# Two-layer forward pass: gated scan, expert mixture, latent attention, feed-forward

A Trainium2 kernel in Tile, and a series of changes to it. Each change is traced through the code, then its result is given.

Sixteen sequences of 512 rows stay resident in SBUF as `xs[b]`, and each part but the closing feed-forward, which writes to `ot`, adds its result back into them. In the first layer `stage1` normalises on VectorE and GpSimd, then convolves and forms the gate on TensorE and ScalarE, `stage2` runs 32 scans per sequence on VectorE and sums them in PSUM by identity matmuls, and `stage3` projects and scores the experts; `stage3(b - 1)` and `stage1(b + 1)` are issued inside the steps of `stage2(b)`. The expert pass, a causal latent attention with key rows on partitions, and a gated feed-forward follow, each with work and PSUM pools that are opened for that phase and closed after it. Tags with two or four slots let neighbouring steps or sequences overlap, and semaphores derived from each tile's writes and reads order the engines.

## The inputs

The reference program's inputs, by name, type and shape:

~~~text
L0_attn_x: float32 [16, 512, 128]
L0_attn_W_in: float32 [512, 128]
L0_attn_conv_w: float32 [256, 1, 4]
L0_attn_conv_b: float32 [256]
L0_attn_A_log: float32 [256, 16]
L0_attn_D: float32 [256]
L0_attn_W_out: float32 [128, 256]
L0_ffn_Wp: float32 [128, 128]
L0_ffn_bp: float32 [128]
L0_ffn_We: float32 [8, 128, 128]
L0_ffn_be: float32 [8, 128]
L0_ffn_Vg: float32 [8, 128, 64]
L1_attn_W_DQ: float32 [128, 32]
L1_attn_W_UQ: float32 [32, 128]
L1_attn_W_QR: float32 [32, 64]
L1_attn_W_DKV: float32 [128, 32]
L1_attn_W_UK: float32 [32, 128]
L1_attn_W_UV: float32 [32, 128]
L1_attn_W_KR: float32 [128, 4]
L1_attn_W_O: float32 [128, 128]
L1_ffn_w1_w: float32 [512, 128]
L1_ffn_w1_s: float32 [512]
L1_ffn_w2_w: float32 [512, 128]
L1_ffn_w2_s: float32 [512]
L1_ffn_h1_w: float32 [512, 512]
L1_ffn_h1_s: float32 [512]
L1_ffn_h2_w: float32 [512, 512]
L1_ffn_h2_s: float32 [512]
L1_ffn_w3_w: float32 [128, 512]
L1_ffn_w3_s: float32 [128]
~~~

## The kernel

This version passes the check below.

~~~python
import math
from contextlib import ExitStack
import concourse.bass as bass
import concourse.tile as tile
from concourse import mybir, bass_isa
from concourse.masks import make_identity
from concourse._compat import with_exitstack
F32 = mybir.dt.float32
AF = mybir.ActivationFunctionType
ALU = mybir.AluOpType
AX = mybir.AxisListType
PSUM = bass.MemoryType.PSUM
P = 128
NB = 16
S = 512
NT = S // P
DM = 128
NS = 16
NK = 4
NE = 8
NG = 4
NH = 16
DH = 8
EPS = 1e-5
RSQ = 1.0 / math.sqrt(12.0)
@with_exitstack
def kernel_body(
    ctx: ExitStack,
    tc: tile.TileContext,
    x: bass.AP,
    w_in: bass.AP,
    conv_row: bass.AP,
    ssm_vec: bass.AP,
    w_out: bass.AP,
    vgt: bass.AP,
    wexp: bass.AP,
    bexp: bass.AP,
    w_lat: bass.AP,
    w_q: bass.AP,
    w_k: bass.AP,
    sel: bass.AP,
    w_uv: bass.AP,
    w_o: bass.AP,
    tab_k: bass.AP,
    tab_q: bass.AP,
    w12: bass.AP,
    h1: bass.AP,
    h2: bass.AP,
    w3: bass.AP,
    ffn_vec: bass.AP,
    s3_row: bass.AP,
    out: bass.AP,
):
    nc = tc.nc
    xr = x.rearrange("(b t p) d -> b p t d", p=P, t=NT)
    outr = out.rearrange("(b t p) d -> b p t d", p=P, t=NT)
    const = ctx.enter_context(tc.tile_pool(name="const", bufs=1))
    persist = ctx.enter_context(tc.tile_pool(name="persist", bufs=1))
    ln = ctx.enter_context(tc.tile_pool(name="ln", bufs=2))
    def load(src, eng, name, shape=None, at=0, pool=const):
        t = pool.tile(list(shape or src.shape), F32, tag=name, name=name)
        n = src.shape[0]
        eng.dma_start(out=t[at : at + n], in_=src)
        return t
    xs = []
    for b in range(NB):
        xt = persist.tile([P, NT, DM], F32, tag=f"x{b}", name=f"x{b}")
        xs.append(xt)
    nc.sync.dma_start(out=xs[0], in_=xr[0])
    win_sb = load(w_in, nc.sync, "win_sb")
    cvw_sb = const.tile([P, NK, 256], F32, tag="cvw_sb", name="cvw_sb")
    nc.gpsimd.dma_start(
        out=cvw_sb.rearrange("p k c -> p (k c)"), in_=conv_row.partition_broadcast(P)
    )
    sv_sb = load(ssm_vec, nc.sync, "sv_sb")
    wout_sb = load(w_out, nc.sync, "wout_sb")
    vgt_sb = load(vgt, nc.sync, "vgt_sb")
    for b in range(1, NB):
        nc.sync.dma_start(out=xs[b], in_=xr[b])
    ident = const.tile([P, P], F32, tag="ident", name="ident")
    make_identity(nc, ident)
    mhalf = const.tile([P, NT], F32, tag="mhalf", name="mhalf")
    nc.gpsimd.memset(mhalf, -0.5)
    wexp_sb = load(wexp, nc.gpsimd, "wexp_sb")
    bexp_sb = load(bexp, nc.gpsimd, "bexp_sb")
    wlat_sb = load(w_lat, nc.gpsimd, "wlat_sb")
    wq_sb = load(w_q, nc.gpsimd, "wq_sb", [96, w_q.shape[1]], at=64)
    wk_sb = load(w_k, nc.gpsimd, "wk_sb")
    sel_sb = load(sel, nc.gpsimd, "sel_sb")
    wuv_sb = load(w_uv, nc.gpsimd, "wuv_sb")
    wo_sb = load(w_o, nc.gpsimd, "wo_sb")
    tabk_sb = load(tab_k, nc.gpsimd, "tabk_sb")
    tabq_sb = load(tab_q, nc.gpsimd, "tabq_sb")
    def layernorm_t(xt, psum, name):
        st = ln.tile([P, NT, 6], F32, tag="st", name=f"st_{name}")
        mv = ln.tile([P, NT, 2], F32, tag="mv", name=f"mv_{name}")
        for t in range(NT):
            nc.vector.bn_stats(st[:, t, :], xt[:, t, :])
        for t in range(NT):
            nc.vector.bn_aggr(mv[:, t, :], st[:, t, :])
        ve = ln.tile([P, NT], F32, tag="ve", name=f"ve_{name}")
        nc.vector.tensor_scalar_add(ve, mv[:, :, 1], EPS)
        rstd = ln.tile([P, NT], F32, tag="rstd", name=f"rstd_{name}")
        nc.gpsimd.tensor_tensor(rstd, ve, mhalf, ALU.pow)
        xn = ln.tile([P, NT, DM], F32, tag="xn", name=f"xn_{name}")
        for t in range(NT):
            nc.vector.tensor_scalar(
                xn[:, t, :], xt[:, t, :], mv[:, t, 0:1], rstd[:, t : t + 1],
                ALU.subtract, ALU.mult,
            )
        ps = psum.tile([P, S], F32, tag="msc", name=f"lnT_{name}")
        for t in range(NT):
            nc.tensor.transpose(ps[:, t * P : (t + 1) * P], xn[:, t, :], ident)
        return ps
    rw = []
    wn = []
    top1 = []
    waug = persist.tile([P, NB * NT, NE + 1], F32, tag="waug", name="waug")
    nc.gpsimd.memset(waug[:, :, NE : NE + 1], 1.0)
    rmax = persist.tile([P, NB // NG], F32, tag="rmax", name="rmax")
    ltri = const.tile([P, NE, NE], F32, tag="ltri", name="ltri")
    nc.gpsimd.memset(ltri, 0.0)
    for e in range(1, NE):
        nc.gpsimd.memset(ltri[:, e, 0:e], 1.0)
    with ExitStack() as xn2_scope:
        xn2p = xn2_scope.enter_context(tc.tile_pool(name="xn2p", bufs=1))
        xn2T = [None] * NB
        gate = xn2_scope.enter_context(tc.tile_pool(name="gate", bufs=2))
        with ExitStack() as sa:
            wk1 = sa.enter_context(tc.tile_pool(name="wk1", bufs=1))
            work = sa.enter_context(tc.tile_pool(name="work", bufs=2))
            scan = sa.enter_context(tc.tile_pool(name="scan", bufs=4))
            psum = sa.enter_context(tc.tile_pool(name="psA", bufs=2, space=PSUM))
            wcv = wk1.tile([P, NK, 256], F32, tag="wcv", name="wcv")
            for k in range(NK):
                nc.vector.tensor_mul(wcv[:, k, :], cvw_sb[:, k, :], win_sb[:, 0:256])
            cb = sv_sb[:, 0:2]
            dd = sv_sb[:, 2:4]
            na = wk1.tile([P, 2 * NS], F32, tag="na", name="na")
            nc.scalar.activation(na, sv_sb[:, 4 : 4 + 2 * NS], AF.Exp)
            nc.vector.tensor_scalar_mul(na, na, -1.0)
            mres = wk1.tile([P, NE, DM], F32, tag="mres", name="mres")
            for e in range(NE):
                pm = psum.tile([P, DM], F32, tag="msc", name=f"pm{e}")
                nc.tensor.matmul(pm, vgt_sb[:, e, :], vgt_sb[:, e, :], start=True, stop=True)
                nc.vector.tensor_sub(mres[:, e, :], ident, pm)
            def stage1(b):
                ps = layernorm_t(xs[b], psum, f"a{b}")
                xnT = work.tile([P, S + NK - 1], F32, tag="xnT", name=f"xnT{b}")
                nc.gpsimd.memset(xnT[:, 0 : NK - 1], 0.0)
                nc.scalar.copy(xnT[:, NK - 1 :], ps)
                xc = work.tile([P, 2, S], F32, tag="xc", name=f"xc{b}")
                sres = work.tile([P, 2, S], F32, tag="sres", name=f"sres{b}")
                for h in range(2):
                    pc = psum.tile([P, S], F32, tag="cv", name=f"pc{b}_{h}")
                    for k in range(NK):
                        nc.tensor.matmul(
                            pc, wcv[:, k, h * P : (h + 1) * P], xnT[:, k : k + S],
                            start=(k == 0), stop=(k == NK - 1),
                        )
                    nc.scalar.activation(xc[:, h, :], pc, AF.Silu, bias=cb[:, h : h + 1])
                for h in range(2):
                    pr = psum.tile([P, S], F32, tag="cv", name=f"pr{b}_{h}")
                    nc.tensor.matmul(
                        pr, win_sb[:, (2 + h) * P : (3 + h) * P], xnT[:, NK - 1 :],
                        start=True, stop=True,
                    )
                    nc.scalar.activation(sres[:, h, :], pr, AF.Silu)
                ex = work.tile([P, 2, S], F32, tag="ex", name=f"ex{b}")
                nc.scalar.activation(ex, xc, AF.Exp, scale=-1.0)
                nc.scalar.activation(ex, ex, AF.Ln, bias=1.0)
                delta = ex
                nc.gpsimd.tensor_add(delta, ex, xc)
                bx = work.tile([P, 2, S], F32, tag="bx", name=f"bx{b}")
                nc.gpsimd.tensor_mul(bx, xc, xc)
                return xc, sres, delta, bx
            def stage2(b, s1):
                xc, sres, delta, bx = s1
                for h in range(2):
                    ys = psum.tile([P, S], F32, tag="ys", name=f"ys{b}_{h}")
                    for n in range(NS):
                        at = scan.tile([P, S], F32, tag="at", name=f"at{b}_{h}_{n}")
                        nc.scalar.activation(
                            at, delta[:, h, :], AF.Exp,
                            scale=na[:, h * NS + n : h * NS + n + 1],
                        )
                        ht = scan.tile([P, S], F32, tag="ht", name=f"ht{b}_{h}_{n}")
                        nc.vector.tensor_tensor_scan(
                            ht, at, bx[:, h, :], 0.0, ALU.mult, ALU.add
                        )
                        nc.tensor.matmul(ys, ident, ht, start=(n == 0), stop=(n == NS - 1))
                        yield
                    nc.vector.tensor_mul(sres[:, h, :], ys, sres[:, h, :])
                    nc.vector.scalar_tensor_tensor(
                        sres[:, h, :], sres[:, h, :], dd[:, h : h + 1], xc[:, h, :],
                        ALU.add, ALU.mult,
                    )
            n2 = [None]
            def stage3(b, y):
                po = psum.tile([P, NT, DM], F32, tag="msc", name=f"po{b}")
                for t in range(NT):
                    for h in range(2):
                        nc.tensor.matmul(
                            po[:, t, :], y[:, h, t * P : (t + 1) * P], wout_sb[:, h, :],
                            start=(h == 0), stop=(h == 1),
                        )
                nc.vector.tensor_add(xs[b], po, xs[b])
                ps = layernorm_t(xs[b], psum, f"b{b}")
                xn2 = xn2p.tile([P, S], F32, tag=f"xn2_{b}", name=f"xn2_{b}")
                nc.scalar.copy(xn2, ps)
                xn2T[b] = xn2
                if b % NG == 0:
                    n2[0] = gate.tile([P, NG * NT, NE], F32, tag="n2", name=f"n2_{b}")
                for t in range(NT):
                    pg = psum.tile([P, NE, DM], F32, tag="pg", name=f"pg{b}_{t}", bufs=1)
                    for q in range(2):
                        nc.tensor.matmul(
                            pg[:, 4 * q : 4 * q + 4, :], xn2[:, t * P : (t + 1) * P],
                            mres[:, 4 * q : 4 * q + 4, :], start=True, stop=True,
                        )
                    sq = work.tile([P, NE, DM], F32, tag="sq", name=f"sq{b}_{t}")
                    nc.scalar.activation(sq, pg, AF.Square)
                    nc.vector.tensor_reduce(
                        n2[0][:, (b % NG) * NT + t, :], sq, AX.X, ALU.add
                    )
                if b % NG == NG - 1:
                    route(b // NG, n2[0])
            def route(g, nn):
                G = NG * NT
                sh3 = [P, G, NE]
                nrm = gate.tile(sh3, F32, tag="nrm", name=f"nrm{g}")
                nc.scalar.activation(nrm, nn, AF.Sqrt)
                mn = gate.tile([P, G], F32, tag="mn", name=f"mn{g}")
                nc.vector.tensor_reduce(mn, nrm, AX.X, ALU.min)
                nc.vector.tensor_sub(nrm, nrm, mn.unsqueeze(2).to_broadcast(sh3))
                nc.scalar.activation(nrm, nrm, AF.Exp, scale=-1.0)
                sm = gate.tile([P, G], F32, tag="sm", name=f"sm{g}")
                nc.vector.tensor_reduce(sm, nrm, AX.X, ALU.add)
                nc.vector.reciprocal(sm, sm)
                r = gate.tile(sh3, F32, tag="r", name=f"r{g}")
                nc.vector.tensor_mul(r, nrm, sm.unsqueeze(2).to_broadcast(sh3))
                nc.vector.tensor_reduce(rmax[:, g : g + 1], r, AX.XY, ALU.max)
                sh4 = [P, G, NE, NE]
                rj = r.unsqueeze(2).to_broadcast(sh4)
                re = r.unsqueeze(3).to_broadcast(sh4)
                eq = gate.tile(sh4, F32, tag="eq", name=f"eq{g}", bufs=1)
                gt = gate.tile(sh4, F32, tag="gt", name=f"gt{g}", bufs=1)
                nc.vector.tensor_tensor(eq, rj, re, ALU.is_equal)
                nc.vector.tensor_tensor(gt, rj, re, ALU.is_gt)
                nc.vector.tensor_mul(
                    eq.rearrange("p g e j -> p g (e j)"),
                    eq.rearrange("p g e j -> p g (e j)"),
                    ltri.rearrange("p e j -> p (e j)").unsqueeze(1).to_broadcast([P, G, NE * NE]),
                )
                nc.vector.tensor_add(gt, gt, eq)
                rank = gate.tile(sh3, F32, tag="rank", name=f"rank{g}")
                nc.vector.tensor_reduce(rank, gt, AX.X, ALU.add)
                w = persist.tile(sh3, F32, tag=f"w{g}", name=f"w{g}")
                nc.vector.scalar_tensor_tensor(w, r, 1.0 / NE, r, ALU.is_gt, ALU.mult)
                nc.vector.scalar_tensor_tensor(w, rank, 1.5, w, ALU.is_lt, ALU.mult)
                sw = gate.tile([P, G], F32, tag="sw", name=f"sw{g}")
                nc.vector.tensor_reduce(sw, w, AX.X, ALU.add)
                nc.vector.scalar_tensor_tensor(sw, sw, 0.0, sw, ALU.is_equal, ALU.add)
                nc.vector.reciprocal(sw, sw)
                nc.vector.tensor_mul(w, w, sw.unsqueeze(2).to_broadcast(sh3))
                t1 = persist.tile(sh3, F32, tag=f"t1_{g}", name=f"t1_{g}")
                nc.vector.tensor_single_scalar(t1, rank, 0.5, ALU.is_lt)
                wn.append(w)
                top1.append(t1)
            cur = stage1(0)
            prev = None
            for b in range(NB):
                nxt = None
                for i, _ in enumerate(stage2(b, cur)):
                    if i == 2 and prev is not None:
                        stage3(b - 1, prev)
                    if i == 14 and b + 1 < NB:
                        nxt = stage1(b + 1)
                prev = cur[1]
                cur = nxt
            stage3(NB - 1, prev)
        gm = gate.tile([P, 1], F32, tag="gm", name="gm", bufs=1)
        nc.vector.tensor_reduce(gm, rmax, AX.X, ALU.max)
        gall = gate.tile([P, 1], F32, tag="gall", name="gall", bufs=1)
        nc.gpsimd.partition_all_reduce(gall, gm, P, bass_isa.ReduceOp.max)
        none = gate.tile([P, 1], F32, tag="none", name="none", bufs=1)
        nc.vector.tensor_single_scalar(none, gall, 1.0 / NE, ALU.is_le)
        for g in range(NB // NG):
            nc.vector.scalar_tensor_tensor(
                waug[:, g * NG * NT : (g + 1) * NG * NT, 0:NE], top1[g], none, wn[g],
                ALU.mult, ALU.add,
            )
        with ExitStack() as sb:
            work = sb.enter_context(tc.tile_pool(name="workB", bufs=2))
            psum = sb.enter_context(tc.tile_pool(name="psB", bufs=2, space=PSUM))
            for b in range(NB):
                pw = psum.tile([NE + 1, NT, P], F32, tag="msc", name=f"pw{b}")
                for t in range(NT):
                    nc.tensor.transpose(pw[:, t, :], waug[:, b * NT + t, :], ident)
                wT = work.tile([NE + 1, NT, P], F32, tag="wT", name=f"wT{b}")
                nc.scalar.copy(wT, pw)
                for t in range(NT):
                    lhs = xn2T[b][:, t * P : (t + 1) * P]
                    pp = psum.tile([P, DM], F32, tag="pp", name=f"pp{b}_{t}")
                    nc.tensor.matmul(pp, lhs, wexp_sb[:, 0:DM], start=True, stop=False)
                    nc.tensor.matmul(pp, wT[:, t, :], bexp_sb, start=False, stop=True)
                    pe = psum.tile([P, NE, DM], F32, tag="pe", name=f"pe{b}_{t}")
                    for q in range(2):
                        nc.tensor.matmul(
                            pe[:, 4 * q : 4 * q + 4, :], lhs,
                            wexp_sb[:, DM * (1 + 4 * q) : DM * (5 + 4 * q)],
                            start=True, stop=True,
                        )
                    xt = xs[b][:, t, :]
                    nc.vector.tensor_add(xt, pp, xt)
                    for e in range(NE):
                        nc.vector.scalar_tensor_tensor(
                            xt, pe[:, e, :], waug[:, b * NT + t, e : e + 1], xt,
                            ALU.mult, ALU.add,
                        )
    ffnw = ctx.enter_context(tc.tile_pool(name="ffnw", bufs=1))
    w12_sb = load(w12, nc.sync, "w12_sb", pool=ffnw)
    h1_sb = load(h1, nc.sync, "h1_sb", pool=ffnw)
    h2_sb = load(h2, nc.sync, "h2_sb", pool=ffnw)
    w3_sb = load(w3, nc.sync, "w3_sb", pool=ffnw)
    fv_sb = load(ffn_vec, nc.sync, "fv_sb", pool=ffnw)
    s3_sb = ffnw.tile([P, DM], F32, tag="s3_sb", name="s3_sb")
    nc.gpsimd.dma_start(out=s3_sb, in_=s3_row.partition_broadcast(P))
    with ExitStack() as sc:
        work = sc.enter_context(tc.tile_pool(name="workC", bufs=2))
        esb = sc.enter_context(tc.tile_pool(name="esb", bufs=4))
        psum = sc.enter_context(tc.tile_pool(name="psC", bufs=1, space=PSUM))
        cmask2 = work.tile([P, 2, P], F32, tag="cmask2", name="cmask2", bufs=1)
        nc.gpsimd.memset(cmask2, 1.0)
        nc.gpsimd.affine_select(
            out=cmask2, in_=cmask2, pattern=[[0, 2], [1, P]], compare_op=ALU.is_ge,
            fill=0.0, base=0, channel_multiplier=-1,
        )
        NV = DH + 1
        vts = []
        for i in range(2):
            v = work.tile([P, NT, NH, NV], F32, tag=f"v{i}", name=f"v{i}", bufs=1)
            nc.gpsimd.memset(v[:, :, :, DH:NV], 1.0)
            vts.append(v)
        def project(b, got):
            ps = layernorm_t(xs[b], psum, f"c{b}")
            xT = work.tile([P, S], F32, tag="xT", name=f"xT{b}")
            nc.scalar.copy(xT, ps)
            yield
            pl = psum.tile([96, S], F32, tag="msc", name=f"pl{b}")
            nc.tensor.matmul(pl, wlat_sb, xT, start=True, stop=True)
            cc = work.tile([96, S], F32, tag="cc", name=f"cc{b}")
            nc.vector.tensor_mul(cc, pl, tabk_sb)
            yield
            pq = psum.tile([P, S], F32, tag="msc", name=f"pq{b}")
            nc.tensor.matmul(pq, wq_sb[64:96, 0:P], cc[64:96, :], start=True, stop=True)
            qr = work.tile([P, S], F32, tag="qr", name=f"qr{b}")
            nc.vector.tensor_mul(qr, pq, tabq_sb)
            yield
            v = vts[b % 2]
            pv = psum.tile([P, NT, NH, DH], F32, tag="msc", name=f"pv{b}")
            for t in range(NT):
                nc.tensor.matmul(
                    pv[:, t, :, :], cc[0:32, t * P : (t + 1) * P], wuv_sb,
                    start=True, stop=True,
                )
            nc.scalar.copy(
                v.rearrange("p t h d -> p (t h) d")[:, :, 0:DH],
                pv.rearrange("p t h d -> p (t h) d"),
            )
            yield
            qT = work.tile([P, 4, S], F32, tag="qT", name=f"qT{b}")
            kT = work.tile([P, 4, S], F32, tag="kT", name=f"kT{b}")
            got.extend([qT, kT, v])
            for g in range(4):
                pq = psum.tile([P, S], F32, tag="msc", name=f"pqg{b}_{g}")
                nc.tensor.matmul(
                    pq, wq_sb[64:96, (1 + g) * P : (2 + g) * P], cc[64:96, :],
                    start=True, stop=False,
                )
                nc.tensor.matmul(
                    pq, sel_sb[:, g * P : (g + 1) * P], qr, start=False, stop=True
                )
                nc.scalar.copy(qT[:, g, :], pq)
                yield
                pk = psum.tile([P, S], F32, tag="msc", name=f"pkg{b}_{g}")
                nc.tensor.matmul(
                    pk, wk_sb[:, g * P : (g + 1) * P], cc[0:40, :], start=True, stop=True
                )
                nc.vector.tensor_copy(kT[:, g, :], pk)
                yield
        OFF = [0, 512, 1024, 896]
        NCOL = 1280
        def attend(b, got, nextp):
            qT, kT, v = got
            attn = work.tile([P, NT, DM], F32, tag="attn", name=f"attn{b}")
            for hh in range(2):
                av = psum.tile([P, NT, DH, NV], F32, tag="av", name=f"av{b}_{hh}")
                for pr in range(4):
                    heads = [8 * hh + 2 * pr, 8 * hh + 2 * pr + 1]
                    pss = [
                        psum.tile([P, 3 * S], F32, tag="sc", name=f"sc{b}_{h}", bufs=2)
                        for h in heads
                    ]
                    for j in range(NT):
                        for h, ps in zip(heads, pss):
                            g, r = h // 4, 32 * (h % 4)
                            nc.tensor.matmul(
                                ps[:, OFF[j] : OFF[j] + S - j * P],
                                kT[r : r + 32, g, j * P : (j + 1) * P],
                                qT[r : r + 32, g, j * P :],
                                start=True, stop=True, tile_position=(r, 0),
                            )
                    es = []
                    for h, ps in zip(heads, pss):
                        e = esb.tile([P, NCOL], F32, tag="e", name=f"e{b}_{h}")
                        nc.vector.tensor_scalar(
                            e, ps[:, 0:NCOL], 80.0, -80.0, ALU.min, ALU.max
                        )
                        nc.scalar.activation(e, e, AF.Exp, scale=RSQ)
                        for lo, step in ((0, S), (896, P)):
                            d = e[:, lo : lo + 2 * step].rearrange("p (a c) -> p a c", c=step)
                            nc.gpsimd.tensor_mul(d[:, :, 0:P], d[:, :, 0:P], cmask2)
                        es.append(e)
                    for h, e in zip(heads, es):
                        for i in range(NT):
                            for j in range(i + 1):
                                at = OFF[j] + (i - j) * P
                                nc.tensor.matmul(
                                    av[:, i, h - 8 * hh, :], e[:, at : at + P], v[:, j, h, :],
                                    start=(j == 0), stop=(j == i),
                                )
                    for _ in range(2):
                        next(nextp, None)
                rs = work.tile([P, NT, DH], F32, tag="rs", name=f"rs{b}_{hh}")
                nc.vector.reciprocal(rs, av[:, :, :, DH])
                nc.vector.tensor_mul(
                    attn.rearrange("p t (h d) -> p t h d", d=DH)[:, :, 8 * hh : 8 * hh + 8, :],
                    av[:, :, :, 0:DH],
                    rs.unsqueeze(3).to_broadcast([P, NT, DH, DH]),
                )
            for _ in nextp:
                pass
            pt = psum.tile([P, S], F32, tag="msc", name=f"pt{b}")
            for t in range(NT):
                nc.tensor.transpose(pt[:, t * P : (t + 1) * P], attn[:, t, :], ident)
            aT = work.tile([P, S], F32, tag="aT", name=f"aT{b}")
            nc.scalar.copy(aT, pt)
            po = psum.tile([P, NT, DM], F32, tag="msc", name=f"poc{b}")
            for t in range(NT):
                nc.tensor.matmul(
                    po[:, t, :], aT[:, t * P : (t + 1) * P], wo_sb, start=True, stop=True
                )
            nc.vector.tensor_add(xs[b], po, xs[b])
        got = []
        for _ in project(0, got):
            pass
        for b in range(NB):
            ngot = []
            nextp = project(b + 1, ngot) if b + 1 < NB else iter(())
            attend(b, got, nextp)
            got = ngot
    with ExitStack() as sd:
        wk1 = sd.enter_context(tc.tile_pool(name="wkD", bufs=1))
        work = sd.enter_context(tc.tile_pool(name="workD", bufs=2))
        psum = sd.enter_context(tc.tile_pool(name="psD", bufs=2, space=PSUM))
        w3s = wk1.tile([P, 4, DM], F32, tag="w3s", name="w3s")
        nc.vector.tensor_mul(w3s, w3_sb, s3_sb.unsqueeze(1).to_broadcast([P, 4, DM]))
        def vec(i, m):
            return fv_sb[:, 4 * i + m : 4 * i + m + 1]
        for b in range(NB):
            ps = layernorm_t(xs[b], psum, f"d{b}")
            xT = work.tile([P, S], F32, tag="xT", name=f"xTd{b}")
            nc.vector.tensor_copy(xT, ps)
            hin = work.tile([P, 4, S], F32, tag="hin", name=f"hin{b}")
            for m in range(4):
                p1 = psum.tile([P, S], F32, tag="mm", name=f"p1_{b}_{m}", bufs=5)
                nc.tensor.matmul(
                    p1, w12_sb[:, m * P : (m + 1) * P], xT, start=True, stop=True
                )
                p2 = psum.tile([P, S], F32, tag="mm", name=f"p2_{b}_{m}", bufs=5)
                nc.tensor.matmul(
                    p2, w12_sb[:, 512 + m * P : 512 + (m + 1) * P], xT, start=True, stop=True
                )
                sg = work.tile([P, S], F32, tag="sg", name=f"sg{b}_{m}")
                nc.scalar.activation(sg, p1, AF.Silu, scale=vec(0, m))
                nc.vector.scalar_tensor_tensor(
                    hin[:, m, :], p2, vec(1, m), sg, ALU.mult, ALU.mult
                )
            for li, wsb in ((2, h1_sb), (3, h2_sb)):
                hout = work.tile([P, 4, S], F32, tag=f"h{li}", name=f"h{li}_{b}")
                for m in range(4):
                    pm = psum.tile([P, S], F32, tag="mm", name=f"pm{li}_{b}_{m}", bufs=5)
                    for k in range(4):
                        nc.tensor.matmul(
                            pm, wsb[:, k, m * P : (m + 1) * P], hin[:, k, :],
                            start=(k == 0), stop=(k == 3),
                        )
                    nc.scalar.activation(hout[:, m, :], pm, AF.Gelu, scale=vec(li, m))
                hin = hout
            po = psum.tile([P, NT, DM], F32, tag="po", name=f"pod{b}", bufs=1)
            for t in range(NT):
                for k in range(4):
                    nc.tensor.matmul(
                        po[:, t, :], hin[:, k, t * P : (t + 1) * P], w3s[:, k, :],
                        start=(k == 0), stop=(k == 3),
                    )
            ot = work.tile([P, NT, DM], F32, tag="ot", name=f"ot{b}")
            nc.vector.tensor_add(ot, po, xs[b])
            nc.sync.dma_start(out=outr[b], in_=ot)
def _rope_tables():
    import numpy as np
    inv = (np.float32(10000.0) ** (-np.arange(0, 4, 2, dtype=np.float32) / np.float32(4))).astype(np.float32)
    ang = (np.arange(S, dtype=np.float32)[:, None] * inv).astype(np.float32).astype(np.float64)
    cos = np.repeat(np.cos(ang).T, 2, axis=0)
    sin = np.repeat(np.sin(ang).T, 2, axis=0)
    sin[0::2] = -sin[0::2]
    return cos.astype(np.float32), sin.astype(np.float32)
def _layout(i):
    import numpy as np
    f = np.float32
    swap = [1, 0, 3, 2]
    cos, sin = _rope_tables()
    a = {}
    a["x"] = i["L0_attn_x"].reshape(NB * S, DM)
    a["w_in"] = i["L0_attn_W_in"].T
    a["conv_row"] = i["L0_attn_conv_w"][:, 0, :].T.reshape(NK * 256)
    a["ssm_vec"] = np.concatenate(
        [
            i["L0_attn_conv_b"].reshape(2, P).T,
            i["L0_attn_D"].reshape(2, P).T,
            i["L0_attn_A_log"].reshape(2, P, NS).transpose(1, 0, 2).reshape(P, 2 * NS),
        ],
        axis=1,
    )
    a["w_out"] = i["L0_attn_W_out"].T.reshape(2, P, DM).transpose(1, 0, 2)
    a["vgt"] = i["L0_ffn_Vg"].transpose(2, 0, 1)
    a["wexp"] = np.concatenate(
        [i["L0_ffn_Wp"].T, i["L0_ffn_We"].transpose(2, 0, 1).reshape(DM, NE * DM)], axis=1
    )
    a["bexp"] = np.concatenate([i["L0_ffn_be"], i["L0_ffn_bp"][None]], axis=0)
    kr = i["L1_attn_W_KR"]
    lat = np.zeros((DM, 96), f)
    lat[:, 0:32] = i["L1_attn_W_DKV"]
    lat[:, 32:36] = kr
    lat[:, 36:40] = kr[:, swap]
    lat[:, 64:96] = i["L1_attn_W_DQ"]
    a["w_lat"] = lat
    qr = i["L1_attn_W_QR"].reshape(32, NH, 4)
    uq = i["L1_attn_W_UQ"].reshape(32, 4, 4, DH)
    uk = i["L1_attn_W_UK"].reshape(32, 4, 4, DH)
    wq = np.zeros((32, 5, P), f)
    wq[:, 0, 0:64] = qr.reshape(32, 64)
    wq[:, 0, 64:128] = qr[:, :, swap].reshape(32, 64)
    wq[:, 1:].reshape(32, 4, 4, 32)[:, :, :, 0:DH] = uq
    wk = np.zeros((40, 4, 4, 32), f)
    wk[0:32, :, :, 0:DH] = uk
    sel = np.zeros((P, 4, 4, 32), f)
    for d in range(4):
        wk[32 + d, :, :, DH + d] = 1.0
        wk[36 + d, :, :, DH + d] = 1.0
        for h in range(NH):
            sel[4 * h + d, h // 4, h % 4, DH + d] = 1.0
            sel[64 + 4 * h + d, h // 4, h % 4, DH + d] = 1.0
    a["w_q"] = wq.reshape(32, 5 * P)
    a["w_k"] = wk.reshape(40, 4 * P)
    a["sel"] = sel.reshape(P, 4 * P)
    a["w_uv"] = i["L1_attn_W_UV"]
    a["w_o"] = i["L1_attn_W_O"]
    tk = np.zeros((96, S), f)
    tk[0:32] = 1.0
    tk[32:36] = cos
    tk[36:40] = sin
    tk[64:96] = 1.0
    a["tab_k"] = tk
    a["tab_q"] = np.concatenate([np.tile(cos, (NH, 1)), np.tile(sin, (NH, 1))], axis=0)
    a["w12"] = np.concatenate([i["L1_ffn_w1_w"].T, i["L1_ffn_w2_w"].T], axis=1)
    a["h1"] = i["L1_ffn_h1_w"].T.reshape(4, P, 512).transpose(1, 0, 2)
    a["h2"] = i["L1_ffn_h2_w"].T.reshape(4, P, 512).transpose(1, 0, 2)
    a["w3"] = i["L1_ffn_w3_w"].T.reshape(4, P, DM).transpose(1, 0, 2)
    a["ffn_vec"] = np.concatenate(
        [i[f"L1_ffn_{n}_s"].reshape(4, P).T for n in ("w1", "w2", "h1", "h2")], axis=1
    )
    a["s3_row"] = i["L1_ffn_w3_s"]
    return {k: np.ascontiguousarray(v) for k, v in a.items()}
def kernel(**inputs):
    import numpy as _np
    import concourse.bacc as _bacc
    import concourse.tile as _tile
    from concourse import mybir as _mybir
    from concourse.bass_utils import run_bass_kernel_spmd as _run
    nc = _bacc.Bacc("TRN2", target_bir_lowering=False, num_devices=1)
    arrays, args = {}, []
    for name, a in _layout({k: _np.asarray(v) for k, v in inputs.items()}).items():
        arrays[f"in_{name}_dram"] = a
        args.append(nc.dram_tensor(f"in_{name}_dram", a.shape, _mybir.dt.from_np(a.dtype), kind="ExternalInput").ap())
    args.append(nc.dram_tensor("out_0_dram", (NB * S, DM), F32, kind="ExternalOutput").ap())
    with _tile.TileContext(nc) as tc:
        kernel_body(tc, *args)
    r = _run(nc, [arrays], core_ids=[0])
    return r.results[0]["out_0_dram"].reshape(NB, S, DM)
~~~

## The check

Each version is built for the chip and then run in the instruction-level simulator with its race detector on. The run must end, and the outputs must be finite and agree with the reference within bounds. A version can fail by a data race (a PSUM bank conflict among them), a semaphore race, a deadlock, NaN or inf, wrong values, a read of memory that it has not written, or a refusal by the build. The simulator fills memory that was never written with NaN and refuses most reads of bytes that still belong to an earlier tile. Tile gives a tile its slot at its first write; tiles of one tag take their slots in the order in which the code first writes them, while other ready work may be reordered; a deadlock over slots is found when the kernel is built.

## Change 1, to the kernel above

~~~diff
--- before.py
+++ after.py
@@ -23,6 +23,8 @@
 DH = 8
 EPS = 1e-5
 RSQ = 1.0 / math.sqrt(12.0)
+LO = math.exp(-80.0 * RSQ)
+HI = math.exp(80.0 * RSQ)
 @with_exitstack
 def kernel_body(
     ctx: ExitStack,
@@ -57,8 +59,8 @@
     const = ctx.enter_context(tc.tile_pool(name="const", bufs=1))
     persist = ctx.enter_context(tc.tile_pool(name="persist", bufs=1))
     ln = ctx.enter_context(tc.tile_pool(name="ln", bufs=2))
-    def load(src, eng, name, shape=None, at=0, pool=const):
-        t = pool.tile(list(shape or src.shape), F32, tag=name, name=name)
+    def load(src, eng, name, shape=None, at=0):
+        t = const.tile(list(shape or src.shape), F32, tag=name, name=name)
         n = src.shape[0]
         eng.dma_start(out=t[at : at + n], in_=src)
         return t
@@ -91,6 +93,13 @@
     wo_sb = load(w_o, nc.gpsimd, "wo_sb")
     tabk_sb = load(tab_k, nc.gpsimd, "tabk_sb")
     tabq_sb = load(tab_q, nc.gpsimd, "tabq_sb")
+    w12_sb = load(w12, nc.gpsimd, "w12_sb")
+    h1_sb = load(h1, nc.gpsimd, "h1_sb")
+    h2_sb = load(h2, nc.gpsimd, "h2_sb")
+    w3_sb = load(w3, nc.gpsimd, "w3_sb")
+    fv_sb = load(ffn_vec, nc.gpsimd, "fv_sb")
+    s3_sb = const.tile([P, DM], F32, tag="s3_sb", name="s3_sb")
+    nc.gpsimd.dma_start(out=s3_sb, in_=s3_row.partition_broadcast(P))
     def layernorm_t(xt, psum, name):
         st = ln.tile([P, NT, 6], F32, tag="st", name=f"st_{name}")
         mv = ln.tile([P, NT, 2], F32, tag="mv", name=f"mv_{name}")
@@ -169,13 +178,14 @@
                 ex = work.tile([P, 2, S], F32, tag="ex", name=f"ex{b}")
                 nc.scalar.activation(ex, xc, AF.Exp, scale=-1.0)
                 nc.scalar.activation(ex, ex, AF.Ln, bias=1.0)
-                delta = ex
+                delta = work.tile([P, 2, S], F32, tag="delta", name=f"delta{b}")
                 nc.gpsimd.tensor_add(delta, ex, xc)
                 bx = work.tile([P, 2, S], F32, tag="bx", name=f"bx{b}")
                 nc.gpsimd.tensor_mul(bx, xc, xc)
-                return xc, sres, delta, bx
+                y = work.tile([P, 2, S], F32, tag="y", name=f"y{b}")
+                return xc, sres, delta, bx, y
             def stage2(b, s1):
-                xc, sres, delta, bx = s1
+                xc, sres, delta, bx, y = s1
                 for h in range(2):
                     ys = psum.tile([P, S], F32, tag="ys", name=f"ys{b}_{h}")
                     for n in range(NS):
@@ -192,7 +202,7 @@
                         yield
                     nc.vector.tensor_mul(sres[:, h, :], ys, sres[:, h, :])
                     nc.vector.scalar_tensor_tensor(
-                        sres[:, h, :], sres[:, h, :], dd[:, h : h + 1], xc[:, h, :],
+                        y[:, h, :], sres[:, h, :], dd[:, h : h + 1], xc[:, h, :],
                         ALU.add, ALU.mult,
                     )
             n2 = [None]
@@ -276,7 +286,7 @@
                         stage3(b - 1, prev)
                     if i == 14 and b + 1 < NB:
                         nxt = stage1(b + 1)
-                prev = cur[1]
+                prev = cur[4]
                 cur = nxt
             stage3(NB - 1, prev)
         gm = gate.tile([P, 1], F32, tag="gm", name="gm", bufs=1)
@@ -318,23 +328,15 @@
                             xt, pe[:, e, :], waug[:, b * NT + t, e : e + 1], xt,
                             ALU.mult, ALU.add,
                         )
-    ffnw = ctx.enter_context(tc.tile_pool(name="ffnw", bufs=1))
-    w12_sb = load(w12, nc.sync, "w12_sb", pool=ffnw)
-    h1_sb = load(h1, nc.sync, "h1_sb", pool=ffnw)
-    h2_sb = load(h2, nc.sync, "h2_sb", pool=ffnw)
-    w3_sb = load(w3, nc.sync, "w3_sb", pool=ffnw)
-    fv_sb = load(ffn_vec, nc.sync, "fv_sb", pool=ffnw)
-    s3_sb = ffnw.tile([P, DM], F32, tag="s3_sb", name="s3_sb")
-    nc.gpsimd.dma_start(out=s3_sb, in_=s3_row.partition_broadcast(P))
     with ExitStack() as sc:
         work = sc.enter_context(tc.tile_pool(name="workC", bufs=2))
         esb = sc.enter_context(tc.tile_pool(name="esb", bufs=4))
         psum = sc.enter_context(tc.tile_pool(name="psC", bufs=1, space=PSUM))
-        cmask2 = work.tile([P, 2, P], F32, tag="cmask2", name="cmask2", bufs=1)
-        nc.gpsimd.memset(cmask2, 1.0)
+        cmask = work.tile([P, P], F32, tag="cmask", name="cmask", bufs=1)
+        nc.gpsimd.memset(cmask, HI)
         nc.gpsimd.affine_select(
-            out=cmask2, in_=cmask2, pattern=[[0, 2], [1, P]], compare_op=ALU.is_ge,
-            fill=0.0, base=0, channel_multiplier=-1,
+            out=cmask, in_=cmask, pattern=[[1, P]], compare_op=ALU.is_ge, fill=0.0,
+            base=0, channel_multiplier=-1,
         )
         NV = DH + 1
         vts = []
@@ -414,13 +416,16 @@
                     es = []
                     for h, ps in zip(heads, pss):
                         e = esb.tile([P, NCOL], F32, tag="e", name=f"e{b}_{h}")
-                        nc.vector.tensor_scalar(
-                            e, ps[:, 0:NCOL], 80.0, -80.0, ALU.min, ALU.max
-                        )
-                        nc.scalar.activation(e, e, AF.Exp, scale=RSQ)
-                        for lo, step in ((0, S), (896, P)):
-                            d = e[:, lo : lo + 2 * step].rearrange("p (a c) -> p a c", c=step)
-                            nc.gpsimd.tensor_mul(d[:, :, 0:P], d[:, :, 0:P], cmask2)
+                        nc.scalar.activation(e, ps[:, 0:NCOL], AF.Exp, scale=RSQ)
+                        nc.vector.tensor_scalar(e, e, LO, HI, ALU.max, ALU.min)
+                        d3 = e[:, 0 : 2 * S].rearrange("p (a c) -> p a c", c=S)[:, :, 0:P]
+                        nc.vector.tensor_tensor(
+                            d3, d3, cmask.unsqueeze(1).to_broadcast([P, 2, P]), ALU.min
+                        )
+                        d2 = e[:, 896:1152].rearrange("p (a c) -> p a c", c=P)
+                        nc.vector.tensor_tensor(
+                            d2, d2, cmask.unsqueeze(1).to_broadcast([P, 2, P]), ALU.min
+                        )
                         es.append(e)
                     for h, e in zip(heads, es):
                         for i in range(NT):
~~~

The change loads the FFN weights into `const` at the start instead of `ffnw`, gives `delta` and `y` their own tiles, and clamps and masks the attention scores after `Exp`. Two things are to be checked: whether all pools open during the scan phase fit together in an SBUF partition, and whether `Exp` followed by the `LO`/`HI` clamp and `cmask` minimum yields the same weights.

When `scan` is opened, `const`, `persist`, `ln`, `xn2p`, `gate`, `wk1` and `work` are all open. With rows rounded up to 32 bytes and each tag counted at its own slots, they take 28.81, 38.28, 4.38, 32, 12.47, 8.13 and 44.06 KiB of a partition without the diff's additions, 168.13 in all. The six early loads add 4 + 8 + 8 + 2 + 0.06 + 0.5 = 22.56 KiB to `const`. Tags `delta` and `y` hold 4 KiB tiles in two slots each, 16 KiB more in `work`. That makes 206.69 KiB. `scan` has four slots of `at` and of `ht`, 2 KiB each, so 16 KiB, and the total is 222.69. The Trainium skill's SBUF page leaves about 208 KiB usable.

At the second place, `Exp` rises with its input and `RSQ` is positive, so bounding the result by `LO` and `HI` equals, up to rounding, bounding the score by -80 and 80. `cmask` holds `HI` or 0, so the minimum keeps a bounded weight or zeroes it. The attention arithmetic holds, but `scan` finds no room.

Verdict: the build refuses it.

Result: the version was refused by the build.

~~~text
ValueError: Not enough space for pool "scan" with 16 kb per partition, max_allocated=0 in MemoryType.SB. There was 1.15625 kb per partition left
  Pool allocated at kernel.py:141
  line 604, in kernel: kernel_body(tc, *args)
~~~

## Change 2, to the kernel above

~~~diff
--- before.py
+++ after.py
@@ -23,6 +23,8 @@
 DH = 8
 EPS = 1e-5
 RSQ = 1.0 / math.sqrt(12.0)
+LO = math.exp(-80.0 * RSQ)
+HI = math.exp(80.0 * RSQ)
 @with_exitstack
 def kernel_body(
     ctx: ExitStack,
@@ -330,11 +332,11 @@
         work = sc.enter_context(tc.tile_pool(name="workC", bufs=2))
         esb = sc.enter_context(tc.tile_pool(name="esb", bufs=4))
         psum = sc.enter_context(tc.tile_pool(name="psC", bufs=1, space=PSUM))
-        cmask2 = work.tile([P, 2, P], F32, tag="cmask2", name="cmask2", bufs=1)
-        nc.gpsimd.memset(cmask2, 1.0)
+        cmask = work.tile([P, P], F32, tag="cmask", name="cmask", bufs=1)
+        nc.gpsimd.memset(cmask, HI)
         nc.gpsimd.affine_select(
-            out=cmask2, in_=cmask2, pattern=[[0, 2], [1, P]], compare_op=ALU.is_ge,
-            fill=0.0, base=0, channel_multiplier=-1,
+            out=cmask, in_=cmask, pattern=[[1, P]], compare_op=ALU.is_ge, fill=0.0,
+            base=0, channel_multiplier=-1,
         )
         NV = DH + 1
         vts = []
@@ -414,13 +416,16 @@
                     es = []
                     for h, ps in zip(heads, pss):
                         e = esb.tile([P, NCOL], F32, tag="e", name=f"e{b}_{h}")
-                        nc.vector.tensor_scalar(
-                            e, ps[:, 0:NCOL], 80.0, -80.0, ALU.min, ALU.max
-                        )
-                        nc.scalar.activation(e, e, AF.Exp, scale=RSQ)
-                        for lo, step in ((0, S), (896, P)):
-                            d = e[:, lo : lo + 2 * step].rearrange("p (a c) -> p a c", c=step)
-                            nc.gpsimd.tensor_mul(d[:, :, 0:P], d[:, :, 0:P], cmask2)
+                        nc.scalar.activation(e, ps[:, 0:NCOL], AF.Exp, scale=RSQ)
+                        nc.vector.tensor_scalar(e, e, LO, HI, ALU.max, ALU.min)
+                        d3 = e[:, 0 : 2 * S].rearrange("p (a c) -> p a c", c=S)[:, :, 0:P]
+                        nc.vector.tensor_tensor(
+                            d3, d3, cmask.unsqueeze(1).to_broadcast([P, 2, P]), ALU.min
+                        )
+                        d2 = e[:, 896:1152].rearrange("p (a c) -> p a c", c=P)
+                        nc.vector.tensor_tensor(
+                            d2, d2, cmask.unsqueeze(1).to_broadcast([P, 2, P]), ALU.min
+                        )
                         es.append(e)
                     for h, e in zip(heads, es):
                         for i in range(NT):
~~~

The change applies `Exp` directly to the PSUM scores, clamps the result to `LO` and `HI`, and applies the causal mask as a VectorE minimum with `cmask`. Two things are to be checked: whether clamping after `Exp` gives the same finite values as clamping before it, and whether the minimum over `d3` and `d2` zeroes exactly the masked entries of all four diagonal blocks.

`RSQ` is 1/sqrt(12), so `LO` is exp(-23.09), about 9.3e-11, and `HI` is exp(23.09), about 1.07e10. The four score matmuls fill columns 0-511, 512-895, 1024-1279 and 896-1023, so all 1280 columns that ScalarE reads from `ps[:, 0:NCOL]` are written. `Exp` is increasing, so bounding its result between `LO` and `HI` gives, up to rounding, what bounding the score at -80 and 80 gave. A finite result above `HI` becomes `HI`, so as long as `Exp` itself gives no infinite result, every element of `e` is finite and positive.

`affine_select` keeps `HI` where column minus partition is at least 0 and fills 0 elsewhere; partitions are keys and columns are queries. `d3` takes columns 0-127 and 512-639, the diagonal blocks of `j` = 0 and 1. `d2` takes 896-1023 and 1024-1151, those of `j` = 3 and 2. A kept entry is at most `HI` and comes through unchanged, and a masked one becomes 0. The two minima follow the clamp on VectorE with a dependency on `e`, and the `av` matmuls depend on all three writes.

Verdict: it passes the check.

Result: the version passed the check.

## Change 3, on top of change 2

~~~diff
--- before.py
+++ after.py
@@ -93,6 +93,13 @@
     wo_sb = load(w_o, nc.gpsimd, "wo_sb")
     tabk_sb = load(tab_k, nc.gpsimd, "tabk_sb")
     tabq_sb = load(tab_q, nc.gpsimd, "tabq_sb")
+    w12_sb = load(w12, nc.gpsimd, "w12_sb")
+    h1_sb = load(h1, nc.gpsimd, "h1_sb")
+    h2_sb = load(h2, nc.gpsimd, "h2_sb")
+    w3_sb = load(w3, nc.gpsimd, "w3_sb")
+    fv_sb = load(ffn_vec, nc.gpsimd, "fv_sb")
+    s3_sb = const.tile([P, DM], F32, tag="s3_sb", name="s3_sb")
+    nc.gpsimd.dma_start(out=s3_sb, in_=s3_row.partition_broadcast(P))
     def layernorm_t(xt, psum, name):
         st = ln.tile([P, NT, 6], F32, tag="st", name=f"st_{name}")
         mv = ln.tile([P, NT, 2], F32, tag="mv", name=f"mv_{name}")
@@ -171,13 +178,14 @@
                 ex = work.tile([P, 2, S], F32, tag="ex", name=f"ex{b}")
                 nc.scalar.activation(ex, xc, AF.Exp, scale=-1.0)
                 nc.scalar.activation(ex, ex, AF.Ln, bias=1.0)
-                delta = ex
+                delta = work.tile([P, 2, S], F32, tag="delta", name=f"delta{b}")
                 nc.gpsimd.tensor_add(delta, ex, xc)
                 bx = work.tile([P, 2, S], F32, tag="bx", name=f"bx{b}")
                 nc.gpsimd.tensor_mul(bx, xc, xc)
-                return xc, sres, delta, bx
+                y = work.tile([P, 2, S], F32, tag="y", name=f"y{b}")
+                return xc, sres, delta, bx, y
             def stage2(b, s1):
-                xc, sres, delta, bx = s1
+                xc, sres, delta, bx, y = s1
                 for h in range(2):
                     ys = psum.tile([P, S], F32, tag="ys", name=f"ys{b}_{h}")
                     for n in range(NS):
@@ -194,7 +202,7 @@
                         yield
                     nc.vector.tensor_mul(sres[:, h, :], ys, sres[:, h, :])
                     nc.vector.scalar_tensor_tensor(
-                        sres[:, h, :], sres[:, h, :], dd[:, h : h + 1], xc[:, h, :],
+                        y[:, h, :], sres[:, h, :], dd[:, h : h + 1], xc[:, h, :],
                         ALU.add, ALU.mult,
                     )
             n2 = [None]
@@ -278,7 +286,7 @@
                         stage3(b - 1, prev)
                     if i == 14 and b + 1 < NB:
                         nxt = stage1(b + 1)
-                prev = cur[1]
+                prev = cur[4]
                 cur = nxt
             stage3(NB - 1, prev)
         gm = gate.tile([P, 1], F32, tag="gm", name="gm", bufs=1)
~~~

The change adds early loads of the FFN weights into `const`, keeps the later `ffnw` loads, and gives `delta` and the gated output `y` their own tiles in `work`. Two things are to be checked: whether `y` is fully written by `stage2` before `stage3` reads it as `prev`, and whether `const`, `work` and the other pools open during the scan fit in an SBUF partition.

`stage2` yields 16 times per half. After the sixteenth, the `scalar_tensor_tensor` writes `y[:, h, :]`, all 512 columns of that half. The `for i, _ in enumerate(stage2(b, cur))` loop ends only when the generator has run past its 32nd yield, so the lines of `h` = 1 are issued before `prev = cur[4]`. `stage3(b - 1, prev)` comes at `i == 2` of the next trip, and its matmuls depend on both VectorE writes. At the first place `y` is complete.

For the second, the pools open before `scan` are `const` 28.81, `persist` 38.28, `ln` 4.38, `xn2p` 32, `gate` 12.47, `wk1` 8.13 and `work` 44.06 KiB in the version it starts from, 168.13 together. The six early loads add 22.56 KiB to `const`. `delta` and `y` are `[P, 2, S]` tiles of 4 KiB in a pool with `bufs=2`, so `work` gains 16 KiB. That is 206.69 KiB. `scan` then asks for 4 x (2 + 2) = 16 KiB, 222.69 in all, while the Trainium skill's SBUF page has about 208 usable. The later `ffnw` pool plays no part, since `scan` is opened first and does not fit.

Verdict: the build refuses it.

Result: the version was refused by the build.

~~~text
ValueError: Not enough space for pool "scan" with 16 kb per partition, max_allocated=0 in MemoryType.SB. There was 1.15625 kb per partition left
  Pool allocated at kernel.py:141
  line 612, in kernel: kernel_body(tc, *args)
~~~

## Change 4, to the kernel above

~~~diff
--- before.py
+++ after.py
@@ -169,7 +169,7 @@
                 ex = work.tile([P, 2, S], F32, tag="ex", name=f"ex{b}")
                 nc.scalar.activation(ex, xc, AF.Exp, scale=-1.0)
                 nc.scalar.activation(ex, ex, AF.Ln, bias=1.0)
-                delta = ex
+                delta = work.tile([P, 2, S], F32, tag="delta", name=f"delta{b}")
                 nc.gpsimd.tensor_add(delta, ex, xc)
                 bx = work.tile([P, 2, S], F32, tag="bx", name=f"bx{b}")
                 nc.gpsimd.tensor_mul(bx, xc, xc)
~~~

The change gives `delta` its own double-buffered tile in `work`, so the gpsimd add of `ex` and `xc` no longer writes in place over `ex`. Two things are to be checked: whether the two slots of tag `delta` let `stage1(b + 1)` write while `stage2(b)` still reads its own, and whether the scan-phase pools with that tag fit in an SBUF partition.

`delta` of sequence `b` is first written by `nc.gpsimd.tensor_add(delta, ex, xc)` in `stage1(b)`. Its readers are the 32 `Exp` activations of `stage2(b)`, 16 for each `delta[:, h, :]`. `stage1(b + 1)` is called at `i == 14` of that loop, with 17 of those activations still to be issued, and its add writes the other slot of the tag. A third tile, `delta` of `b + 2`, is first written at `i == 14` of `stage2(b + 1)` and takes the slot of `b`. All 32 readers of that slot stand earlier in the code and none of them depends on the new write, so the add waits for them and then proceeds. `ex` now has the add as its last reader, which frees its slot, and the sum is the same ln(1 + exp(-xc)) + xc.

In SBUF the tag costs two slots of 2 x 512 x 4 bytes, 8 KiB. The pools open before `scan` hold 168.13 KiB without it. With it and the 16 KiB of `scan` the phase takes 192.13 KiB, under the 208 or so usable in a partition.

Verdict: it passes the check.

Result: the version passed the check.

## Change 5, on top of change 2

~~~diff
--- before.py
+++ after.py
@@ -59,8 +59,8 @@
     const = ctx.enter_context(tc.tile_pool(name="const", bufs=1))
     persist = ctx.enter_context(tc.tile_pool(name="persist", bufs=1))
     ln = ctx.enter_context(tc.tile_pool(name="ln", bufs=2))
-    def load(src, eng, name, shape=None, at=0, pool=const):
-        t = pool.tile(list(shape or src.shape), F32, tag=name, name=name)
+    def load(src, eng, name, shape=None, at=0):
+        t = const.tile(list(shape or src.shape), F32, tag=name, name=name)
         n = src.shape[0]
         eng.dma_start(out=t[at : at + n], in_=src)
         return t
@@ -93,6 +93,13 @@
     wo_sb = load(w_o, nc.gpsimd, "wo_sb")
     tabk_sb = load(tab_k, nc.gpsimd, "tabk_sb")
     tabq_sb = load(tab_q, nc.gpsimd, "tabq_sb")
+    w12_sb = load(w12, nc.gpsimd, "w12_sb")
+    h1_sb = load(h1, nc.gpsimd, "h1_sb")
+    h2_sb = load(h2, nc.gpsimd, "h2_sb")
+    w3_sb = load(w3, nc.gpsimd, "w3_sb")
+    fv_sb = load(ffn_vec, nc.gpsimd, "fv_sb")
+    s3_sb = const.tile([P, DM], F32, tag="s3_sb", name="s3_sb")
+    nc.gpsimd.dma_start(out=s3_sb, in_=s3_row.partition_broadcast(P))
     def layernorm_t(xt, psum, name):
         st = ln.tile([P, NT, 6], F32, tag="st", name=f"st_{name}")
         mv = ln.tile([P, NT, 2], F32, tag="mv", name=f"mv_{name}")
@@ -175,9 +182,10 @@
                 nc.gpsimd.tensor_add(delta, ex, xc)
                 bx = work.tile([P, 2, S], F32, tag="bx", name=f"bx{b}")
                 nc.gpsimd.tensor_mul(bx, xc, xc)
-                return xc, sres, delta, bx
+                y = work.tile([P, 2, S], F32, tag="y", name=f"y{b}")
+                return xc, sres, delta, bx, y
             def stage2(b, s1):
-                xc, sres, delta, bx = s1
+                xc, sres, delta, bx, y = s1
                 for h in range(2):
                     ys = psum.tile([P, S], F32, tag="ys", name=f"ys{b}_{h}")
                     for n in range(NS):
@@ -194,7 +202,7 @@
                         yield
                     nc.vector.tensor_mul(sres[:, h, :], ys, sres[:, h, :])
                     nc.vector.scalar_tensor_tensor(
-                        sres[:, h, :], sres[:, h, :], dd[:, h : h + 1], xc[:, h, :],
+                        y[:, h, :], sres[:, h, :], dd[:, h : h + 1], xc[:, h, :],
                         ALU.add, ALU.mult,
                     )
             n2 = [None]
@@ -278,7 +286,7 @@
                         stage3(b - 1, prev)
                     if i == 14 and b + 1 < NB:
                         nxt = stage1(b + 1)
-                prev = cur[1]
+                prev = cur[4]
                 cur = nxt
             stage3(NB - 1, prev)
         gm = gate.tile([P, 1], F32, tag="gm", name="gm", bufs=1)
@@ -320,14 +328,6 @@
                             xt, pe[:, e, :], waug[:, b * NT + t, e : e + 1], xt,
                             ALU.mult, ALU.add,
                         )
-    ffnw = ctx.enter_context(tc.tile_pool(name="ffnw", bufs=1))
-    w12_sb = load(w12, nc.sync, "w12_sb", pool=ffnw)
-    h1_sb = load(h1, nc.sync, "h1_sb", pool=ffnw)
-    h2_sb = load(h2, nc.sync, "h2_sb", pool=ffnw)
-    w3_sb = load(w3, nc.sync, "w3_sb", pool=ffnw)
-    fv_sb = load(ffn_vec, nc.sync, "fv_sb", pool=ffnw)
-    s3_sb = ffnw.tile([P, DM], F32, tag="s3_sb", name="s3_sb")
-    nc.gpsimd.dma_start(out=s3_sb, in_=s3_row.partition_broadcast(P))
     with ExitStack() as sc:
         work = sc.enter_context(tc.tile_pool(name="workC", bufs=2))
         esb = sc.enter_context(tc.tile_pool(name="esb", bufs=4))
~~~

The change moves the FFN weight loads from `ffnw` into `const` at the start, on the gpsimd queue, and has `stage2` write its gated output to a new `work` tile `y`. Two things are to be checked: whether the pools open during the scan fit in an SBUF partition, and whether `y` holds both halves of the gated result when `stage3` reads it.

The SBUF pools open when `scan` is opened are `const`, `persist`, `ln`, `xn2p`, `gate`, `wk1` and `work`. In the version it starts from they hold 28.81, 38.28, 4.38, 32, 12.47, 8.13 and 44.06 KiB of a partition, 168.13 together. The loads moved to the start add 4 + 8 + 8 + 2 + 0.06 + 0.5 = 22.56 KiB to `const`, which stays open to the end. Tag `y` is a 4 KiB tile with two slots, 8 KiB more in `work`; `delta` is still `ex` and costs nothing. The sum is 198.69 KiB. `scan` has `bufs=4` with 2 KiB for `at` and 2 KiB for `ht`, so 16 KiB. Together they need 214.69 KiB, and 224 active less 16 of descriptor scratch leaves 208.

At the second place, the `scalar_tensor_tensor` writes `y[:, h, :]` for `h` = 0 and 1. The loop over `stage2` ends only after the second write, and `prev = cur[4]` follows it, so `stage3` would read a full tile. The data path is complete, but the build stops at `scan`, for which no space is left.

Verdict: the build refuses it.

Result: the version was refused by the build.

~~~text
ValueError: Not enough space for pool "scan" with 16 kb per partition, max_allocated=0 in MemoryType.SB. There was 9.15625 kb per partition left
  Pool allocated at kernel.py:141
  line 604, in kernel: kernel_body(tc, *args)
~~~
